# A change to a kernel

A Trainium2 kernel in Tile. Each change is traced through the code before it is run; then its result is given, and at the end why.

## The reference

~~~python
import numpy as np
import jax
import jax.numpy as jnp
def _softmax(x, axis=-1):
    return jax.nn.softmax(x, axis=axis)
def _gelu(x):
    return jax.nn.gelu(x, approximate=True)
def _silu(x):
    return jax.nn.silu(x)
def _sigmoid(x):
    return jax.nn.sigmoid(x)
def _layernorm(x, axis=-1, eps=1e-05):
    m = jnp.mean(x, axis=axis, keepdims=True)
    v = jnp.var(x, axis=axis, keepdims=True)
    return (x - m) / jnp.sqrt(v + eps)
def _scatter_add(tgt, idx, src, axis=0):
    return tgt.at[idx].add(src)
def _segment_sum(src, seg, n):
    return jax.ops.segment_sum(src, seg, n)
kernel_name = 'mk_adaln_d1_jaxref_r8_7e6d00'
def setup_inputs(seed: int=0):
    np.random.seed(seed)
    _w = jnp.asarray
    def _L0_attn_setup():
        import jax, jax.numpy as jnp
        import numpy as np
        B, S, D = (8, 256, 128)
        EPS = 1e-07
        def _loc_weights(steps):
            idx = jnp.arange(steps)
            location = jnp.abs(idx[None, :] - idx[:, None]).astype(jnp.float32)
            lw = 1.0 / (location + EPS) * (location != 0).astype(jnp.float32)
            return lw
        key = jax.random.key(seed)
        kx, kw = jax.random.split(key)
        x = jax.random.normal(kx, (B, S, D), dtype=jnp.float32)
        limit = float(np.sqrt(6.0 / (D + D)))
        W = jax.random.uniform(kw, (D, D), dtype=jnp.float32, minval=-limit, maxval=limit)
        b = jnp.zeros((D,), dtype=jnp.float32)
        return {'x': x, 'W': W, 'b': b}
    _L0_attn_in = _L0_attn_setup()
    def _L0_ffn_setup():
        import jax, jax.numpy as jnp
        import numpy as np
        D_MODEL, D_FF, N_EXPERTS, TOP_K = (128, 512, 8, 2)
        BATCH, SEQ = (2, 256)
        key = jax.random.key(seed)
        ks = jax.random.split(key, 10)
        s = 0.02
        return {'x': jax.random.normal(ks[0], (BATCH, SEQ, D_MODEL), jnp.float32), 'Wg': jax.random.normal(ks[1], (D_MODEL, N_EXPERTS), jnp.float32) * s, 'W1': jax.random.normal(ks[2], (N_EXPERTS, D_MODEL, D_FF), jnp.float32) * s, 'b1': jnp.zeros((N_EXPERTS, D_FF), jnp.float32), 'W2': jax.random.normal(ks[3], (N_EXPERTS, D_FF, D_MODEL), jnp.float32) * s, 'b2': jnp.zeros((N_EXPERTS, D_MODEL), jnp.float32), 'Ws1': jax.random.normal(ks[4], (D_MODEL, D_FF), jnp.float32) * s, 'bs1': jnp.zeros((D_FF,), jnp.float32), 'Ws2': jax.random.normal(ks[5], (D_FF, D_MODEL), jnp.float32) * s, 'bs2': jnp.zeros((D_MODEL,), jnp.float32)}
    _L0_ffn_in = _L0_ffn_setup()
    _L0_c = _w((lambda *s: np.random.randn(*s).astype(np.float32) * 0.05)(8, 128))
    _L0_wmod = _w((lambda *s: np.random.randn(*s).astype(np.float32) * 0.05)(128, 6 * 128) * 128 ** (-0.5))
    _d = {'L0_attn_x': _L0_attn_in['x'], 'L0_attn_W': _L0_attn_in['W'], 'L0_attn_b': _L0_attn_in['b'], 'L0_ffn_Wg': _L0_ffn_in['Wg'], 'L0_ffn_W1': _L0_ffn_in['W1'], 'L0_ffn_b1': _L0_ffn_in['b1'], 'L0_ffn_W2': _L0_ffn_in['W2'], 'L0_ffn_b2': _L0_ffn_in['b2'], 'L0_ffn_Ws1': _L0_ffn_in['Ws1'], 'L0_ffn_bs1': _L0_ffn_in['bs1'], 'L0_ffn_Ws2': _L0_ffn_in['Ws2'], 'L0_ffn_bs2': _L0_ffn_in['bs2'], 'L0_c': _L0_c, 'L0_wmod': _L0_wmod}
    _x0 = _d['L0_attn_x']
    _d['L0_attn_x'] = jax.random.normal(jax.random.fold_in(jax.random.key(seed), 1), (8, 1024, 128), dtype=_x0.dtype)
    del _x0
    return _d
def reference(L0_attn_x, L0_attn_W, L0_attn_b, L0_ffn_Wg, L0_ffn_W1, L0_ffn_b1, L0_ffn_W2, L0_ffn_b2, L0_ffn_Ws1, L0_ffn_bs1, L0_ffn_Ws2, L0_ffn_bs2, L0_c, L0_wmod):
    def _L0_attn_ref(x, W, b):
        import jax, jax.numpy as jnp
        import numpy as np
        B, S, D = (8, 256, 128)
        EPS = 1e-07
        def _loc_weights(steps):
            idx = jnp.arange(steps)
            location = jnp.abs(idx[None, :] - idx[:, None]).astype(jnp.float32)
            lw = 1.0 / (location + EPS) * (location != 0).astype(jnp.float32)
            return lw
        steps = x.shape[1]
        x_tran = jnp.matmul(x, W) + b
        weights = jnp.einsum('bsd,btd->bst', x_tran, x)
        lw = _loc_weights(steps)
        weights = jnp.exp(jnp.tanh(weights * lw))
        off_diag = 1.0 - jnp.eye(steps, dtype=weights.dtype)
        weights = weights * off_diag
        weights = weights / (jnp.sum(weights, axis=-1, keepdims=True) + EPS)
        return jnp.matmul(weights, x)
    def _L0_ffn_ref(x, Wg, W1, b1, W2, b2, Ws1, bs1, Ws2, bs2):
        import jax, jax.numpy as jnp
        import numpy as np
        D_MODEL, D_FF, N_EXPERTS, TOP_K = (128, 512, 8, 2)
        BATCH, SEQ = (2, 256)
        B, S, D = x.shape
        xf = x.reshape(B * S, D)
        T = B * S
        logits = xf @ Wg
        top_vals, top_idx = jax.lax.top_k(logits, TOP_K)
        top_w = jax.nn.softmax(top_vals, axis=-1)
        combine = jnp.zeros((T, N_EXPERTS), x.dtype).at[jnp.arange(T)[:, None], top_idx].add(top_w)
        h = jax.nn.relu(jnp.einsum('td,edf->tef', xf, W1) + b1)
        sparse = jnp.einsum('te,tef,efd->td', combine, h, W2)
        sparse = sparse + combine @ b2
        shared = jax.nn.relu(xf @ Ws1 + bs1) @ Ws2 + bs2
        out = sparse + shared
        return out.reshape(B, S, D)
    x = L0_attn_x
    mod = (_silu(L0_c) @ L0_wmod).reshape(L0_c.shape[0], 6, 1, -1)
    sa, ca, ga, sb, cb, gb = (mod[:, 0], mod[:, 1], mod[:, 2], mod[:, 3], mod[:, 4], mod[:, 5])
    ga = (2 * (ga >= 0) - 1) * jnp.maximum(jnp.abs(ga), 0.25)
    gb = (2 * (gb >= 0) - 1) * jnp.maximum(jnp.abs(gb), 0.25)
    h = _layernorm(x, axis=-1) * (1 + ca) + sa
    x = x + ga * _L0_attn_ref(h, L0_attn_W, L0_attn_b)
    h = _layernorm(x, axis=-1) * (1 + cb) + sb
    x = x + gb * _L0_ffn_ref(h, L0_ffn_Wg, L0_ffn_W1, L0_ffn_b1, L0_ffn_W2, L0_ffn_b2, L0_ffn_Ws1, L0_ffn_bs1, L0_ffn_Ws2, L0_ffn_bs2)
    return x
_drawn_inputs = setup_inputs
def setup_inputs(seed=0):
    import zlib
    import numpy as np
    out = dict(_drawn_inputs(seed))
    spreads = {'L0_attn_b': (0.0, 0.8),
     'L0_ffn_b1': (0.0, 0.8),
     'L0_ffn_b2': (0.0, 0.462),
     'L0_ffn_bs1': (0.0, 0.8),
     'L0_ffn_bs2': (0.0, 0.336)}
    factors = {'L0_attn_W': 8.0,
     'L0_ffn_Wg': 2.872,
     'L0_ffn_W1': 5.207,
     'L0_ffn_W2': 4.073,
     'L0_ffn_Ws1': 3.706,
     'L0_ffn_Ws2': 2.849}
    for name, (base, spread) in spreads.items():
        noise = np.random.default_rng([zlib.crc32(name.encode()), seed]).standard_normal(out[name].shape)
        drawn = base * np.exp(spread * noise) if base else spread * noise
        out[name] = jnp.asarray(drawn.astype(out[name].dtype))
    for name, factor in factors.items():
        out[name] = (out[name] * factor).astype(out[name].dtype)
    return out
~~~

## The kernel

This version passes the check below. Parts that the changes do not touch are left out, as marked.

~~~python
from contextlib import ExitStack
import concourse.bass as bass
import concourse.tile as tile
from concourse import mybir
from concourse.masks import make_identity
from concourse._compat import with_exitstack
F32 = mybir.dt.float32
F32R = mybir.dt.float32r
BF16 = mybir.dt.bfloat16
I32 = mybir.dt.int32
AF = mybir.ActivationFunctionType
ALU = mybir.AluOpType
AX = mybir.AxisListType
PSUM = bass.MemoryType.PSUM
DRAM = bass.MemoryType.DRAM
LN_EPS = 1e-5
ATT_EPS = 1e-7
FLOOR = 0.25
LOWEST = -3.0e38
MAGIC = 0x5F3759DF
NOWHERE = 1 << 20
@with_exitstack
# ... lines 23 to 40 left out
):
    nc = tc.nc
    B, S, D = x.shape
    E, _, DFF = W1.shape
    P = 128
    K = 2
    assert D == P
    NB = S // P
    H = 512
    NH = S // H
    HB = H // P
    FC = DFF // P
    G = 256
    GB = G // P
    NTOK = B * S
    CAP = NTOK + G
    NT = (NTOK * K + E * (G - 1)) // G
    R = D + 2
    NROW = E * CAP + G
    O_B1, O_W2 = 2 * DFF, 2 * DFF + FC
    O_B2 = O_W2 + FC * D
    WR = O_B2 + D
    from collections import deque
    PE, POOL = mybir.EngineType.PE, mybir.EngineType.Pool
    RYB = 4
    const = ctx.enter_context(tc.tile_pool(name="const", bufs=1))
    p1 = ctx.enter_context(tc.tile_pool(name="p1", bufs=1))
    p2 = ctx.enter_context(tc.tile_pool(name="p2", bufs=2))
    p3 = ctx.enter_context(tc.tile_pool(name="p3", bufs=3))
    p4 = ctx.enter_context(tc.tile_pool(name="p4", bufs=4))
    p8 = ctx.enter_context(tc.tile_pool(name="p8", bufs=8))
    pry = ctx.enter_context(tc.tile_pool(name="pry", bufs=RYB))
    small = ctx.enter_context(tc.tile_pool(name="small", bufs=2))
    dram = ctx.enter_context(tc.tile_pool(name="dram", bufs=1, space=DRAM))
    ps_mm = ctx.enter_context(tc.tile_pool(name="ps_mm", bufs=3, space=PSUM))
    ps_av = ctx.enter_context(tc.tile_pool(name="ps_av", bufs=3, space=PSUM))
    ps_tp = ctx.enter_context(tc.tile_pool(name="ps_tp", bufs=2, space=PSUM))
    def bank_mm(name: str):
        return ps_mm.tile([P, H], F32, tag="mm", name=name)
    def bank_av(name: str):
        return ps_av.tile([P, H], F32, tag="av", name=name)
    def bank_tp(name: str):
        return ps_tp.tile([P, H], F32, tag="tp", name=name)
    STEPS = NB + 2
    CAP = NTOK + P
    NROW = E * CAP + P
    WB = WR + DFF
    NF = (K * NTOK - E * (G - 1) + G - 1) // G
    NT = NF + (K * NTOK - NF * G + E * (P - 1)) // P
    PLAN = {0: (0,) * 10, 1: (0, 0, 0, 0, 0, 0, 0, 0, 1, 1), 2: (0, 1, 0, 1, 0, 0, 1, 0, 1, 0), 3: (1, 0, 0, 0, 0, 1, 1, 1, 1, 1)}
    ROUTE = (4, 5, 6, 8), (3, 3, 2)
    R0 = ((5, 6, 7, 9), (0, 8))
    R1 = ROUTE
    R2 = ((6, 7, 8, 10), (8,))
    R3 = ROUTE
    R4 = ROUTE
    R5 = ROUTE
    R6 = ((3, 4, 5, 7), (2, 3, 3))
    R7 = ((4, 5, 6, 7), (3, 3, 2))
    ROUTES = {0: R0, 1: R1, 2: R2, 3: R3, 4: R4, 5: R5, 6: R6, 7: R7}
    ORDER = ((4, 0), (4, 6), (4, 6), (4, 6), (1, 23), (3, 37), (12, 0))
    SOONB = (1,)
    PADS = 1
    AHEAD = 19
    S_XR = 80
    S_WB = 77
    RC = 4
    MC = 8
    W1_STEP = tuple(range(8, 16))
    W2_STEP = 12
    NSH = 4
    N1 = (3, 3, 3, 3, 3, 3, 3)
    LAG = 4
    LAGX = 4
    HP = 0
    N2P = (0,)
    NPRE = 4
    RPRE = 6
    SOON = 400
    SOON2 = 300
    NACT = 4
    rows_d = dram.tile([NROW, R], F32, name="rows_d")
    res_d = dram.tile([NTOK * K, D], F32, name="res_d")
    wblk_d = dram.tile([E * P, WB], F32, name="wblk_d")
    mod_d = dram.tile([B, 6 * D], F32, name="mod_d")
    bsum_d = dram.tile([E, D], F32, name="bsum_d")
    lw1_d = dram.tile([2 * S], F32, name="lw1_d")
    lwx_d = dram.tile([P * 2 * S], F32, name="lwx_d")
    wblk_v = wblk_d.rearrange("(e p) c -> e p c", p=P)
    NV = E * FC + FC + 1
    R_BS1, R_BA = E * FC, E * FC + FC
    x1s = [const.tile([P, NB, D], F32, name=f"x1_{b}") for b in range(B)]
    def load_x(b: int):
        nc.sync.dma_start(x1s[b], x[b].rearrange("(n p) d -> p n d", p=P))
    x_0 = x[0].rearrange("(n p) d -> p n d", p=P)
    nc.sync.dma_start(x1s[0][:, 0:HB, :], x_0[:, 0:HB, :])
    nc.sync.dma_start(x1s[0][:, HB:NB, :], x_0[:, HB:NB, :])
    crow = p4.tile([B, P], F32, tag="sh", name="crow")
    nc.scalar.dma_start(crow, c)
    wmod_sb = p4.tile([P, 6 * D], F32, tag="wt", name="wmod_sb")
    nc.scalar.dma_start(wmod_sb[:, 0 : 2 * D], wmod[:, 0 : 2 * D])
    W_sb = p4.tile([P, D], F32, tag="wt", name="W_sb")
    nc.sync.dma_start(W_sb, W)
    load_x(1)
    nc.sync.dma_start(wmod_sb[:, 2 * D : 6 * D], wmod[:, 2 * D : 6 * D])
    vrows = p4.tile([NV, P], F32, tag="wt", name="vrows")
    nc.sync.dma_start(vrows[R_BA:NV, :], b_attn.rearrange("(o p) -> o p", o=1))
    nc.sync.dma_start(vrows[0:R_BS1, :], b1.rearrange("e (f p) -> (e f) p", p=P))
    nc.sync.dma_start(vrows[R_BS1:R_BA, :], bs1.rearrange("(f p) -> f p", p=P))
    t_f = const.tile([P, 1], F32, name="t_f")
    nc.gpsimd.memset(t_f, 0.0)
    nc.scalar.activation(t_f, t_f, AF.Exp)
    LOFF = S - P
    LN = LOFF + S
    LW = 2 * S
    LC = LW // P
    off_i = p4.tile([P, LC], I32, tag="sh", name="off_i")
    nc.gpsimd.iota(off_i, pattern=[[1, LC]], base=-S, channel_multiplier=LC)
    ident = const.tile([P, P], F32, name="ident")
    make_identity(nc, ident)
    off = p4.tile([P, LC], F32, tag="sh", name="off")
    lw1 = p4.tile([P, LC], F32, tag="sh", name="lw1")
    with tc.high_priority():
        nc.vector.tensor_copy(off, off_i)
        nc.vector.scalar_tensor_tensor(off, off, -1.0, off, op0=ALU.mult, op1=ALU.max)
        nc.vector.tensor_scalar_add(lw1, off, ATT_EPS)
        nc.vector.reciprocal(lw1, lw1)
        lw_ready = nc.vector.scalar_tensor_tensor(
            lw1, off, 0.0, lw1, op0=ALU.not_equal, op1=ALU.mult
        )
    nc.sync.dma_start(lw1_d.rearrange("(p c) -> p c", c=LC), lw1)
    nc.scalar.dma_start(
        lwx_d.rearrange("(p w) -> p w", w=LW), lw1_d.partition_broadcast(P)
    )
    lw = const.tile([P, LN], F32, name="lw")
    lw_read = nc.sync.dma_start(
        lw,
        lwx_d[P : P + P * (LW - 1)].rearrange("(p w) -> p w", w=LW - 1)[:, 0:LN],
    )
    offdiag = const.tile([P, P], F32, name="offdiag")
    nc.gpsimd.memset(offdiag, 1.0)
    nc.gpsimd.affine_select(
        out=offdiag,
        in_=offdiag,
        compare_op=ALU.not_equal,
        fill=0.0,
        base=0,
        pattern=[[-1, P]],
        channel_multiplier=1,
    )
    pc = bank_tp("pc")[:, :B]
    nc.tensor.transpose(pc, crow, ident[:B, :B])
    siluT = const.tile([P, B], F32, name="siluT")
    exp_c = nc.scalar.activation(siluT, pc, AF.Exp, scale=-1.0)
    mod0 = p4.tile([P, 2, D], F32, tag="sh", name="mod0")
    def first_modulation():
        nc.vector.tensor_scalar_add(siluT, siluT, 1.0)
        nc.vector.reciprocal(siluT, siluT)
        nc.vector.tensor_mul(siluT, siluT, pc)
        columns(0)
        sbc = p4.tile([P, P], F32, tag="sh", name="sbc")
        nc.scalar.copy(sbc, siluT[:, 0:1].to_broadcast([P, P]))
        pm0 = bank_tp("pm0")[:, : 2 * D]
        nc.tensor.matmul(pm0, sbc, wmod_sb[:, 0 : 2 * D], start=True, stop=True)
        nc.scalar.copy(mod0[:, 0, :], pm0[:, 0:D])
        nc.scalar.activation(mod0[:, 1, :], pm0[:, D : 2 * D], AF.Identity, bias=1.0)
        mods[0] = mod0
    mcols = const.tile([P, 4, B], F32, name="mcols")
    def columns(j: int):
        pmc = bank_tp(f"pmc_{j}")[:, : 2 * B]
        for i in range(2):
            o = (3 * j // 2 + i) * D
            nc.tensor.matmul(
                pmc[:, i * B : (i + 1) * B],
                wmod_sb[:, o : o + D],
                siluT,
                start=True,
                stop=True,
            )
        nc.scalar.copy(mcols[:, j, :], pmc[:, 0:B])
        nc.scalar.activation(
            mcols[:, j + 1, :], pmc[:, B : 2 * B], AF.Identity, bias=1.0
        )
    def floored(g, sgn):
        nc.vector.tensor_scalar(sgn, g, 0.0, 2.0, op0=ALU.is_ge, op1=ALU.mult)
        nc.vector.tensor_scalar_add(sgn, sgn, -1.0)
        nc.vector.scalar_tensor_tensor(g, g, -1.0, g, op0=ALU.mult, op1=ALU.max)
        nc.vector.scalar_tensor_tensor(g, g, FLOOR, sgn, op0=ALU.max, op1=ALU.mult)
    mods = {}
    def load_mod(b: int):
        t = p3.tile([P, 5, D], F32, tag="mod", name=f"mod_{b}")
        nc.sync.dma_start(
            t.rearrange("p j d -> p (j d)"), mod_d[b, 0 : 5 * D].partition_broadcast(P)
        )
        mods[b] = t
    gb = const.tile([P, B, D], F32, name="gb")
    cols = const.tile([P, NV], F32, name="cols")
    def vectors():
        pcol = bank_tp("pcol")
        nc.tensor.transpose(pcol[:, :NV], vrows, ident[:NV, :NV])
        nc.vector.tensor_copy(cols, pcol[:, :NV])
    def modulations():
        columns(2)
        mrow = p3.tile([B, 6, D], F32, tag="hid", name="mrow")
        for j in range(2):
            pm = bank_tp(f"pm_{j}")
            nc.tensor.matmul(
                pm[:B, : 3 * D],
                siluT,
                wmod_sb[:, 3 * j * D : 3 * (j + 1) * D],
                start=True,
                stop=True,
            )
            nc.vector.tensor_copy(
                mrow[:, 3 * j : 3 * (j + 1), :].rearrange("b j d -> b (j d)"),
                pm[:B, : 3 * D],
            )
        msgn = p4.tile([B, D], F32, tag="sh", name="msgn")
        for j in (1, 4):
            nc.vector.tensor_scalar_add(mrow[:, j, :], mrow[:, j, :], 1.0)
        for j in (2, 5):
            floored(mrow[:, j, :], msgn)
        nc.sync.dma_start(mod_d, mrow.rearrange("b j d -> b (j d)"))
        nc.sync.dma_start(gb, mod_d[:, 5 * D : 6 * D].partition_broadcast(P))
    def soon():
        return tc.high_priority(offset=SOON)
    def split(hi, lo, src, eng=nc.vector):
        (nc.scalar.copy if eng is nc.vector or not HP else eng.tensor_copy)(hi, src)
        eng.tensor_sub(lo, src, hi.bitcast(F32))
    W_hi = const.tile([P, D], F32R, name="W_hi")
    W_lo = const.tile([P, D], F32R, name="W_lo")
    with tc.issue_after(exp_c.ins):
        split(W_hi, W_lo, W_sb, nc.gpsimd)
    def normalize(dst, src, kind: str, name: str, nact: int = NB, then=None):
        st = small.tile([P, NB, nc.vector.BN_STATS_DIM], F32, tag=f"st{kind}", name=f"st_{name}")
        mv = small.tile([P, NB, nc.vector.BN_AGGR_DIM], F32, tag=f"mv{kind}", name=f"mv_{name}")
        for i in range(NB):
            nc.vector.bn_stats(st[:, i, :], src[:, i, :])
            nc.vector.bn_aggr(mv[:, i, :], st[:, i, :])
        if then:
            then()
        v = small.tile([P, NB], F32, tag=f"v{kind}", name=f"v_{name}")
        nc.vector.tensor_scalar_add(v, mv[:, :, 1], LN_EPS)
        y = small.tile([P, NB], F32, tag=f"y{kind}", name=f"y_{name}")
        a = small.tile([P, NB], F32, tag=f"a{kind}", name=f"a_{name}")
        yi, vi = y.bitcast(I32), v.bitcast(I32)
        nc.vector.tensor_scalar(yi, vi, 1, None, op0=ALU.arith_shift_right)
        nc.vector.tensor_scalar(yi, yi, -1, MAGIC, op0=ALU.mult, op1=ALU.add)
        for _ in range(3):
            nc.vector.tensor_mul(a, y, y)
            nc.vector.scalar_tensor_tensor(a, a, -0.5, v, op0=ALU.mult, op1=ALU.mult)
            nc.vector.scalar_tensor_tensor(y, a, 1.5, y, op0=ALU.add, op1=ALU.mult)
        last = nc.vector.scalar_tensor_tensor(
            a, mv[:, :, 0], -1.0, y, op0=ALU.mult, op1=ALU.mult
        )
        for i in range(NB - nact):
            last = nc.vector.tensor_scalar(
                dst[:, i, :],
                src[:, i, :],
                y[:, i : i + 1],
                a[:, i : i + 1],
                op0=ALU.mult,
                op1=ALU.add,
            )
        for i in range(NB - nact, NB):
            nc.scalar.activation(
                dst[:, i, :],
                src[:, i, :],
                AF.Identity,
                bias=a[:, i : i + 1],
                scale=y[:, i : i + 1],
            )
        return last
    def transposed(hi, lo, src, name: str, mod=None):
        n = hi.shape[-1] // P
        for g in range(0, n, HB):
            m = min(HB, n - g)
            pt = bank_tp(f"pt_{name}_{g}")
            for i in range(m):
                nc.tensor.transpose(pt[:, i * P : (i + 1) * P], src(g + i), ident)
            part = slice(g * P, (g + m) * P)
            with soon():
                if mod is None:
                    split(hi[:, part], lo[:, part], pt[:, : m * P])
                    continue
                times, plus = mod
                nc.scalar.activation(
                    hi[:, part], pt[:, : m * P], AF.Identity, bias=plus, scale=times
                )
                full = p4.tile([P, H], F32, tag="sh", name=f"full_{name}_{g}")[:, : m * P]
                nc.vector.tensor_scalar(
                    full, pt[:, : m * P], times, plus, op0=ALU.mult, op1=ALU.add
                )
                nc.vector.tensor_sub(lo[:, part], full, hi[:, part].bitcast(F32))
    def modulated(hd, b: int, j: int, eng, m: int):
        for g in range(0, NB, m):
            hg = hd[:, g : g + m, :]
            mod = mods[b]
            eng.tensor_mul(hg, hg, mod[:, j + 1 : j + 2, :].to_broadcast([P, m, D]))
            eng.tensor_add(hg, hg, mod[:, j : j + 1, :].to_broadcast([P, m, D]))
    def column(j: int, b: int):
        return mcols[:, j + 1, b : b + 1], mcols[:, j, b : b + 1]
    def product3(acc, a_hi, a_lo, b_hi, b_lo):
        nc.tensor.matmul(acc, a_hi, b_hi, start=True, stop=False)
        nc.tensor.matmul(acc, a_hi, b_lo, start=False, stop=False)
        nc.tensor.matmul(acc, a_lo, b_hi, start=False, stop=True)
    hs, hTs, qTs, pavs, wts, openers = {}, {}, {}, {}, {}, {}
    QB = 3
    def norm1(b: int, then=None):
        h = p2.tile([P, NB, D + 1], F32, tag="h", name=f"h_{b}")
        nc.gpsimd.memset(h[:, :, D : D + 1], 1.0)
        hd = h[:, :, 0:D]
        a = normalize(hd, x1s[b], "a", f"a{b}", NB if b else NACT, then)
        hs[b] = h
        if b:
            modulated(hd, b, 0, nc.gpsimd, NB)
        return a.ins
    def turn_h(b: int, g: int):
        h = hs[b]
        if g == 0:
            hTs[b] = p1.tile([P, 2, S], F32R, tag="hT", name=f"hT_{b}")
        hT = hTs[b][:, :, g * H : (g + 1) * H]
        transposed(
            hT[:, 0, :], hT[:, 1, :], lambda i: h[:, g * HB + i, 0:D], f"h{b}_{g}",
            None if b else column(0, b),
        )
    def queries(b: int):
        hT = hTs[b]
        qT = p1.tile([P, 2, S], F32R, tag="qT", name=f"qT_{b}")
        for g in range(NH):
            q = slice(g * H, (g + 1) * H)
            pq = bank_mm(f"pq_{b}_{g}")
            product3(pq, W_hi, W_lo, hT[:, 0, q], hT[:, 1, q])
            ba = cols[:, R_BA : R_BA + 1]
            with soon():
                nc.scalar.activation(qT[:, 0, q], pq, AF.Identity, bias=ba)
                nc.vector.scalar_tensor_tensor(
                    qT[:, 1, q],
                    pq,
                    ba,
                    qT[:, 0, q].bitcast(F32),
                    op0=ALU.add,
                    op1=ALU.subtract,
                )
        qTs[b] = qT
    def scores(b: int, n: int):
        hT, qT = hTs[b], qTs[b]
        wt = p4.tile([P, S], F32, tag="wt", name=f"wt_{b}_{n}")
        keys = slice(n * P, (n + 1) * P)
        for g in range(NH):
            q = slice(g * H, (g + 1) * H)
            psc = bank_mm(f"psc_{b}_{n}_{g}")
            product3(psc, hT[:, 0, keys], hT[:, 1, keys], qT[:, 0, q], qT[:, 1, q])
            l0 = g * H - n * P + LOFF
            with soon():
                nc.vector.tensor_mul(wt[:, q], psc, lw[:, l0 : l0 + H])
        with tc.high_priority(offset=SOON2):
            nc.scalar.activation(wt, wt, AF.Tanh)
            nc.scalar.activation(wt, wt, AF.Exp)
            nc.vector.tensor_mul(wt[:, keys], wt[:, keys], offdiag)
        wts[b, n] = wt
    def attend(b: int, n: int):
# ... lines 403 to 405 left out
        for i in range(NB):
            o = (i % QB) * (D + 1)
            opens = n == 0 and i % QB == 0
            with ExitStack() as after:
                if n == 0 and not opens:
                    after.enter_context(tc.issue_after(openers[b, i // QB]))
                mm = nc.tensor.matmul(
# ... lines 413 to 415 left out
                    start=opens,
                    stop=(n == NB - 1 and i in (QB - 1, 2 * QB - 1, NB - 1)),
                )
            if opens:
                openers[b, i // QB] = mm.ins
    def attended(b: int):
        mod, x1 = mods[b], x1s[b]
        for j, pa in enumerate(pavs.pop(b)):
            m = min(QB, NB - j * QB)
            pv = pa[:, : m * (D + 1)].rearrange("p (i d) -> p i d", d=D + 1)
            den = small.tile([P, QB], F32, tag="den", name=f"den_{b}_{j}")
            nc.vector.tensor_scalar_add(den[:, :m], pv[:, :, D], ATT_EPS)
            nc.vector.reciprocal(den[:, :m], den[:, :m])
            av = p4.tile([P, QB, D], F32, tag="sh", name=f"av_{b}_{j}")
            for i in range(m):
                nc.vector.scalar_tensor_tensor(
                    av[:, i, :],
                    pv[:, i, 0:D],
                    den[:, i : i + 1],
                    mod[:, 2, :],
                    op0=ALU.mult,
                    op1=ALU.mult,
                )
            xp = x1[:, j * QB : j * QB + m, :]
            nc.vector.tensor_add(xp, xp, av[:, :m, :])
    Wgx = const.tile([P, 2, E], F32R, name="Wgx")
    ws1 = const.tile([P, 2, DFF], F32R, name="ws1")
    ws2 = const.tile([P, FC, D], F32, name="ws2")
    rank = const.tile([P, NB, E], F32, name="rank")
    ecap = const.tile([P, NB, E], F32, name="ecap")
    before = const.tile([P, P], BF16, name="before")
    ones = const.tile([P, P], BF16, name="ones")
    cum = const.tile([P, 2, NB + 1, E], BF16, name="cum")
    pad = const.tile([P, R], F32, name="pad")
    first = const.tile([P, E], F32, name="first")
    wrow = const.tile([P, E], F32, name="wrow")
    upto = const.tile([P, E, E], F32, name="upto")
    def row_group(ins):
        tc.add_to_no_dep_group("rows", ins)
    def row_writer(ins):
        tc.declare_no_dep(ins, group="rows", reason="each writes rows of its own")
        row_group(ins)
    def iota_f32(dst, pattern, base, mult, name: str):
        t = p4.tile(list(dst.shape), I32, tag="sh", name=name)
        nc.gpsimd.iota(t, pattern=pattern, base=base, channel_multiplier=mult)
        nc.vector.tensor_copy(dst, t)
    def routing_constants():
        Wg_sb = p4.tile([P, E], F32, tag="sh", name="Wg_sb")
# ... lines 464 to 469 left out
        iota_f32(t_f, [[0, 1]], 0, 1, "t_i")
        nc.gpsimd.memset(upto, 1.0)
        nc.gpsimd.affine_select(
            out=upto,
            in_=upto,
# ... lines 475 to 479 left out
        )
        nc.gpsimd.memset(ones, 1.0)
        nc.gpsimd.affine_select(
            out=before,
            in_=ones,
# ... lines 485 to 489 left out
        )
        nc.gpsimd.memset(cum, 0.0)
        nc.gpsimd.memset(pad, 0.0)
        nc.gpsimd.memset(pad.bitcast(I32)[:, D : D + 1], NOWHERE)
        w = nc.sync.dma_start(rows_d[E * CAP : NROW, :], pad)
        row_writer(w.ins)
    def mixture_constants():
        w1f = p4.tile([P, DFF], F32, tag="sh", name="ws1_f")
        nc.sync.dma_start(w1f, Ws1)
        split(ws1[:, 0, :], ws1[:, 1, :], w1f, nc.gpsimd)
        nc.sync.dma_start(ws2, Ws2.rearrange("(f p) d -> p f d", p=P))
        bsum = p4.tile([E, 2, D], F32, tag="sh", name="bsum")
# ... lines 502 to 509 left out
    def expert_w1(e: int):
        f = p4.tile([P, DFF], F32, tag="sh", name=f"w1f_{e}")
        nc.sync.dma_start(f, W1[e])
        s = p3.tile([P, 2, DFF], F32R, tag="hid", name=f"w1s_{e}")
        split(s[:, 0, :], s[:, 1, :], f, nc.gpsimd)
        nc.sync.dma_start(
            wblk_v[e, :, 0:O_B1], s.rearrange("p j f -> p (j f)").bitcast(F32)
        )
        nc.sync.dma_start(wblk_v[e, :, WR:WB], f)
    def expert_w2(e: int):
        nc.sync.dma_start(
            wblk_v[e, :, O_W2:O_B2].rearrange("p (f d) -> p f d", d=D),
            W2[e].rearrange("(f p) d -> p f d", p=P),
        )
        nc.sync.dma_start(wblk_v[e, :, O_B2:WR], bsum_d[e].partition_broadcast(P))
    def first_of_largest(v, name: str):
        m = small.tile([P, NB], F32, tag=f"m{name[0]}", name=f"m_{name}")
        nc.vector.tensor_reduce(m, v, AX.X, ALU.max)
        oh = small.tile([P, NB, E], F32, tag=f"oh{name[0]}", name=f"oh_{name}")
        nc.vector.tensor_tensor(
            oh, v, m.unsqueeze(2).to_broadcast([P, NB, E]), ALU.is_equal
        )
        nc.vector.tensor_mul(oh, oh, rank)
        r = small.tile([P, NB], F32, tag="r", name=f"r_{name}")
        nc.vector.tensor_reduce(r, oh, AX.X, ALU.max)
        nc.vector.tensor_tensor(
            oh, oh, r.unsqueeze(2).to_broadcast([P, NB, E]), ALU.is_equal
        )
        return m, oh
    h2Ts, sts, lgs, picks, plis = {}, {}, {}, {}, {}
    def stage(b: int):
        st = p2.tile([P, NB, K, R], F32, tag="stage", name=f"stage_{b}")
        nc.gpsimd.iota(
            st.bitcast(I32)[:, :, :, D],
            pattern=[[K * P, NB], [1, K]],
            base=b * S * K,
            channel_multiplier=K,
        )
        sts[b] = st
    def norm2(b: int):
        st = sts[b]
        hd = st[:, :, 0, 0:D]
        normalize(hd, x1s[b], "f", f"f{b}")
        if b not in N2P:
            modulated(hd, b, 3, nc.vector, NB)
            nc.scalar.copy(st[:, :, 1, 0:D], hd)
    def turn_m(b: int):
        st = sts[b]
        pool, tag = (p3, "big") if b < B - 1 else (p1, "hT")
        h2T = pool.tile([P, 2, S], F32R, tag=tag, name=f"h2T_{b}")
        transposed(
            h2T[:, 0, :], h2T[:, 1, :], lambda i: st[:, i, 0, 0:D], f"m{b}",
            column(2, b) if b in N2P else None,
        )
        if b in N2P:
            hd = st[:, :, 0, 0:D]
            modulated(hd, b, 3, nc.gpsimd, HB)
            nc.scalar.copy(st[:, :, 1, 0:D], hd)
        h2Ts[b] = h2T
    def logits(b: int):
# ... lines 570 to 580 left out
        lg = small.tile([P, NB, E], F32, tag="lg", name=f"lg_{b}")
# ... lines 582 to 585 left out
    def pick(b: int):
# ... lines 587 to 590 left out
        ohs = small.tile([P, NB, E], BF16, tag="ohs", name=f"ohs_{b}")
# ... lines 592 to 604 left out
    def place(b: int):
# ... lines 606 to 614 left out
        pl = small.tile([P, NB, E], F32, tag="pl", name=f"pl_{b}")
        nc.vector.tensor_add(pl, ppl.rearrange("p (n e) -> p n e", e=E), ecap)
        plf = small.tile([P, NB, K], F32, tag="plf", name=f"plf_{b}")
        pk = small.tile([P, NB, E], F32, tag="pk", name=f"pk_{b}")
# ... lines 619 to 621 left out
        pli = small.tile([P, NB, K], I32, tag="pli", name=f"pli_{b}")
        nc.vector.tensor_copy(pli, plf)
        plis[b] = pli
    def scatter(b: int, blocks):
        st, pli = sts[b], plis[b]
        for i in blocks:
            for k in range(K):
                s = nc.gpsimd.indirect_dma_start(
                    out=rows_d,
                    out_offset=bass.IndirectOffsetOnAxis(ap=pli[:, i, k : k + 1], axis=0),
# ... lines 632 to 638 left out
    def full_tiles(b: int):
        return max(0, -((E * (G - 1) - K * S * (b + 1)) // G))
    tabs, started = {}, {}
    known = []
    def expose():
        for t in range(len(tabs), len(known)):
            tabs[t] = known[t]
    def table(b: int, n: int):
# ... lines 647 to 649 left out
        cnt = small.tile([P, E], F32, tag="t_cnt", name=f"t_cnt_{b}")
# ... lines 651 to 653 left out
        new = small.tile([P, E], F32, tag="t_new", name=f"t_new_{b}")
# ... lines 655 to 661 left out
    def last_table(cnt, done):
        b = B - 1
        ends = small.tile([P, E], I32, tag="t_ends", name="t_ends")
        nc.vector.tensor_add(ends, cnt, ecap[:, 0, :])
        pads.extend((ends, e) for e in range(E))
        rest = small.tile([P, E], F32, tag="t_rest", name="t_rest")
# ... lines 668 to 670 left out
        head = small.tile([P, E], F32, tag="t_head", name="t_head")
        tp = small.tile([P, 1], F32, tag="t_tp", name="t_tp")
# ... lines 673 to 695 left out
    def assign(name: str, cnt, done, more: int, g: int, head, n: int, b: int):
        def vec(tag: str, dt=F32, w: int = E):
            return small.tile([P, w], dt, tag=f"t_{tag}", name=f"t_{tag}_{name}")
# ... lines 699 to 707 left out
        ee = small.tile([P, E, E], F32, tag="t_ee", name=f"t_ee_{name}")
        nc.vector.tensor_mul(ee, upto, left.unsqueeze(1).to_broadcast([P, E, E]))
        end = vec("end")
        nc.vector.tensor_reduce(end, ee, AX.X, ALU.add)
# ... lines 712 to 718 left out
        if done is None:
            nc.vector.tensor_scalar_mul(row, beg, -1.0)
        else:
            nc.vector.tensor_sub(row, done, beg)
        nc.vector.scalar_tensor_tensor(
# ... lines 724 to 737 left out
    XR = [(p8, "xr")] * 8
    WBS = [(p3, "wb")] * 3
    MORE = [(p2, "h"), (p3, "mod")]
    XR_END = MORE + XR[:6] + MORE + XR[6:]
    WB_END = [(p1, "qT")] + WBS
    at_end, now = {}, [0]
    def buffer(what: str, usual, end, step: int):
        if now[0] < step:
            return usual[0]
        at_end[what] = at_end.get(what, -1) + 1
        return end[at_end[what] % len(end)]
    def fetch_rows(t: int):
        tt, i, b = tabs[t]
        m = GB if t < NF else 1
        _, (r, e) = nc.values_load_multi_w_load_instructions(
            tt[i : i + 1, 0:2],
# ... lines 754 to 765 left out
        xr = pool.tile([P, m, R], F32, tag=tag, name=f"xr_{t}")
# ... lines 767 to 774 left out
        if t < NF:
            tc.declare_no_dep(w.ins, group="pads", reason="a full tile has no padding")
        xrs[t] = xr
    def fetch_weights(t: int):
        r = wrows.pop(t)
        pool, tag = buffer("weights", WBS, WB_END, S_WB)
        wb = pool.tile([P, WR], F32R, tag=tag, name=f"wb_{t}")
        wf = wb.bitcast(F32)
        if t < NF:
            nc.sync.dma_start(wf, wblk_d[bass.ds(r, P), 0:WR])
        else:
            nc.sync.dma_start(wf[:, 0 : WB - O_B1], wblk_d[bass.ds(r, P), O_B1:WB])
        wbs[t] = wb
    def turn(t: int):
        xr = xrs[t]
        if t < NF:
            hT = p4.tile([P, 2, G], F32R, tag="rhT", name=f"rhT_{t}")
            transposed(hT[:, 0, :], hT[:, 1, :], lambda i: xr[:, i, 0:D], f"r{t}")
        else:
            hT = p4.tile([P, P], F32, tag="rhT", name=f"rhT_{t}")
            pt = bank_tp(f"pt_r{t}")[:, :P]
            nc.tensor.transpose(pt, xr[:, 0, 0:D], ident)
            with soon():
                nc.scalar.copy(hT, pt)
        rhTs[t] = hT
    def up(name: str, w, hT_hi, hT_lo, bias):
        hid = p3.tile([P, FC, G], F32, tag="hid", name=f"hid_{name}")
        for f in range(0, FC, 2):
            pu = bank_mm(f"pu_{name}_{f}").rearrange("p (k g) -> p k g", k=2)
            for k in range(2):
                fs = slice((f + k) * P, (f + k + 1) * P)
                product3(pu[:, k, :], w[:, 0, fs], w[:, 1, fs], hT_hi, hT_lo)
            with soon():
                for k in range(2):
                    nc.scalar.activation(
# ... lines 810 to 812 left out
    def up_short(t: int, w, hT, bias):
        hid = p3.tile([P, FC, P], F32, tag="hid", name=f"hid_{t}")
        pu = bank_mm(f"pu_r{t}")
        for f in range(FC):
            fs = slice(f * P, (f + 1) * P)
            nc.tensor.matmul(pu[:, fs], w[:, fs], hT, start=True, stop=True)
        with soon():
            for f in range(FC):
                src, dst = pu[:, f * P : (f + 1) * P], hid[:, f, :]
                if f < NSH:
                    nc.scalar.activation(dst, src, AF.Relu, bias=bias(f))
                else:
                    nc.vector.tensor_scalar(
                        dst, src, bias(f), 0.0, op0=ALU.add, op1=ALU.max
                    )
        return hid
    def down(acc, hid, w):
        for i in range(hid.shape[-1] // P):
            o = slice(i * P, (i + 1) * P)
            for f in range(FC):
                nc.tensor.matmul(
                    acc[:, o],
                    hid[:, f, o],
                    w[:, f, :],
                    start=(f == 0),
                    stop=(f == FC - 1),
                )
# ... lines 840 to 854 left out
    def down_routed(t: int):
        xr, hid, wf = xrs.pop(t), hids.pop(t), wbs.pop(t).bitcast(F32)
        m = GB if t < NF else 1
        pd = bank_tp(f"pd_r{t}")[:, : m * D]
        if t >= NF:
# ... lines 860 to 862 left out
        y = pry.tile([P, m, D], F32, tag="ry", name=f"ry_{t}")
        nc.vector.tensor_add(
            y,
            pd.rearrange("p (i d) -> p i d", d=D),
            wf[:, o + DFF : o + DFF + D].unsqueeze(1).to_broadcast([P, m, D]),
        )
        nc.vector.tensor_mul(
            y, y, xr[:, :, D + 1 : D + 2].to_broadcast([P, m, D])
        )
        for i in range(m):
            s = nc.gpsimd.indirect_dma_start(
                out=res_d,
                out_offset=bass.IndirectOffsetOnAxis(
# ... lines 876 to 884 left out
    def up_shared(b: int, r: int):
        h2T = h2Ts[b]
        q = slice(r * G, (r + 1) * G)
        hids[b, r] = up(
            f"s{b}_{r}",
            ws1,
            h2T[:, 0, q],
            h2T[:, 1, q],
            lambda f: cols[:, R_BS1 + f : R_BS1 + f + 1],
        )
    def down_shared(b: int, r: int):
        pd = bank_tp(f"pd_s{b}_{r}")[:, :G]
        down(pd, hids.pop((b, r)), ws2)
        t = pry.tile([P, GB, D], F32, tag="ry", name=f"sh_{b}_{r}")
        with soon():
            nc.vector.tensor_mul(
                t,
                pd.rearrange("p (i d) -> p i d", d=D),
                gb[:, b : b + 1, :].to_broadcast([P, GB, D]),
            )
        xp = x1s[b][:, r * GB : (r + 1) * GB, :]
        nc.vector.tensor_add(xp, xp, t)
# ... lines 907 to 914 left out
    def ahead(what: str, upto: int, do, ready):
        while at[what] < min(upto, len(units)):
            u = units[at[what]]
            if isinstance(u, int):
                if not ready(u):
                    break
                do(u)
            at[what] += 1
    def fetch():
        i = at["up"]
        at["call"] += 1
        ahead("rows", i + RPRE, fetch_rows, lambda t: t in tabs)
        ahead("weights", i + NPRE, fetch_weights, lambda t: t in tabs)
        for t in xrs:
            called.setdefault(t, at["call"])
    def half_up():
        i = at["up"]
        fetch()
        ahead("turn", i + 3, turn, lambda t: t in xrs and called[t] + lag[0] <= at["call"])
        ahead("turn", i + 1, turn, lambda t: True)
        if i < len(units):
            u = units[i]
            up_routed(u) if isinstance(u, int) else up_shared(*u)
            at["up"] += 1
    def half_down():
        if at["down"] < at["up"] - (at["up"] < len(units)):
            u = units[at["down"]]
            down_routed(u) if isinstance(u, int) else down_shared(*u)
            at["down"] += 1
    def fill(n: int):
        for _ in range(n):
            half_up()
            half_down()
    RES = [(p4, "wt")] * 4 + [(p3, "wb")] * 3 + [(p2, "stage")] * 2 + [(p2, "h")] * 2
    RES += [(p1, "qT"), (p3, "big")]
    PAIRS = {B - 2: "rhT", B - 1: "sh"}
    taken = []
    def results(b: int, i: int, n: int):
        pool, tag = RES[len(taken) % len(RES)] if n == HB else (p4, PAIRS[b])
        taken.append(b)
        y = pool.tile([P, n, K, D], F32, tag=tag, name=f"res_{b}_{i}")
        t0 = b * S + i * P
        nc.sync.dma_start(
            y.rearrange("p n k d -> p n (k d)"),
            res_d[t0 * K : (t0 + n * P) * K, :].rearrange(
                "(n p k) d -> p n (k d)", p=P, k=K
            ),
        )
        u = y[:, :, 0, :]
        nc.gpsimd.tensor_add(u, u, y[:, :, 1, :])
        nc.vector.tensor_mul(u, u, gb[:, b : b + 1, :].to_broadcast([P, n, D]))
        return u
    def store(b: int, i: int, n: int, u):
        nc.vector.tensor_add(u, u, x1s[b][:, i : i + n, :])
        nc.sync.dma_start(
            out[b, i * P : (i + n) * P, :].rearrange("(n p) d -> p n d", p=P), u
        )
    tasks, placed = {}, []
    def at_step(i: int, what, *args):
        tasks.setdefault(i, []).append((what, *args))
    for b in range(B):
        (m, l, p, c), sends = ROUTES.get(b, ROUTE)
        i = (b + 1) * STEPS
        at_step(i + m, turn_m, b)
        at_step(i + l, logits, b)
        at_step(i + p, pick, b)
        at_step(i + c, place, b)
        k = 0
        for j, n in enumerate(sends):
            if n:
                at_step(i + c + j, scatter, b, range(k, k + n))
            k += n
        assert k == NB
        last = i + c + len(sends)
        at_step(last, expose)
    for e in range(E):
        at_step(W1_STEP[e], expert_w1, e)
        at_step(W2_STEP + e, expert_w2, e)
    at_step(RC, routing_constants)
    at_step(MC, mixture_constants)
    with tc.manual_schedule(engines={PE, POOL}):
        with tc.high_priority(), tc.issue_after(lw_ready.ins):
            h_0 = norm1(0, first_modulation)
        ctx.enter_context(tc.issue_after(h_0))
        ctx.enter_context(tc.issue_after(lw_read.ins))
        vectors()
        turn_h(0, 0)
        turn_h(0, 1)
        modulated(hs[0][:, :, 0:D], 0, 0, nc.gpsimd, HB)
        queries(0)
        modulations()
        load_mod(0)
        for step in range(last + 1):
            b, n = step // STEPS, step % STEPS
            now[0] = step
            lag[0] = LAG if b < B else LAGX
            if n == 0 and b + 1 < B:
                if b:
                    load_x(b + 1)
                load_mod(b + 1)
            if n == 0 and 0 < b <= B:
                with soon() if b in SOONB else ExitStack():
                    attended(b - 1)
            if n < NB and b < B:
                scores(b, n)
            if n == NB and b + 1 < B:
                turn_h(b + 1, 0)
            if n == NB + 1 and b + 1 < B:
                queries(b + 1)
            if n >= 2 and b < B:
                attend(b, n - 2)
            if n == NB and b + 1 < B:
                turn_h(b + 1, 1)
            due = tasks.pop(step, [])
            if n == 0 and 0 < b <= B:
                with soon() if b in SOONB else ExitStack():
                    norm2(b - 1)
            if placed:
                k = placed.pop()
                if k:
                    table(k, full_tiles(k) - len(known))
            for what, *args in due:
                if what == expose:
                    what(*args)
            if b + 1 < B and n == N1[b]:
                norm1(b + 1)
            if n == 7 and b < B:
                stage(b)
            write_pads(PADS)
            fetch()
            fill(PLAN.get(b, (1,) * STEPS)[n])
            for what, *args in due:
                if what != expose:
                    what(*args)
                if what == place:
                    placed.append(*args)
        lag[0] = 2
        parts = [(b, i, HB) for b in range(B - 1) for i in range(0, NB, HB)][:-1]
        parts += [(B - 2, i, GB) for i in range(HB, NB, GB)]
        parts += [(B - 1, i, GB) for i in range(0, NB, GB)]
        parts = deque(parts)
        ready = deque()
        while at["down"] < len(units):
            write_pads(PADS)
            u = units[at["down"]]
            tail = at["down"] > units.index(NT - 1)
            if tail:
                for _ in range(1 if taken else AHEAD):
                    if parts:
                        p = parts.popleft()
                        ready.append((*p, results(*p)))
            fill(1)
            if tail:
                while ready and (ready[0][0], ready[0][1] + ready[0][2]) <= (
                    u[0],
                    (u[1] + 1) * GB,
                ):
                    store(*ready.popleft())
_INS = [
    "L0_attn_x",
    "L0_attn_W",
    "L0_attn_b",
    "L0_ffn_Wg",
    "L0_ffn_W1",
    "L0_ffn_b1",
    "L0_ffn_W2",
    "L0_ffn_b2",
# ... lines 1082 to 1088 left out
_OUTS = [((8, 1024, 128), "float32")]
def kernel(**inputs):
# ... lines 1091 to 1097 left out
    for name in _INS:
        a = _np.ascontiguousarray(inputs[name])
        arrays[f"in_{name}_dram"] = a
        args.append(nc.dram_tensor(f"in_{name}_dram", a.shape, _mybir.dt.from_np(a.dtype), kind="ExternalInput").ap())
    for i, (shape, dtype) in enumerate(_OUTS):
        dt = _mybir.dt.from_np(_np.dtype(dtype))
        args.append(nc.dram_tensor(f"out_{i}_dram", shape, dt, kind="ExternalOutput").ap())
    with _tile.TileContext(nc) as tc:
        kernel_body(tc, *args)
    r = _run(nc, [arrays], core_ids=[0])
# ... lines 1108 to 1110 left out
~~~

## The check

Each version is built for the chip and then run in the instruction-level simulator with its race detector on. The run must end, and the outputs must be finite and agree with the reference within bounds. A version can fail by a data race, a semaphore race, a deadlock, NaN or inf, wrong values, a read of memory that it has not written, or a refusal by the build. The simulator fills memory that was never written with NaN and refuses most reads of bytes that still belong to an earlier tile. Tile gives a tile its slot at its first write; tiles of one tag take their slots in the order in which the code first writes them, while other ready work may be reordered; a deadlock over slots is found when the kernel is built.

## Change 1, to the kernel above

~~~diff
--- before.py
+++ after.py
@@ -113,12 +113,14 @@
     LAG = 4
     LAGX = 4
     HP = 0
-    N2P = (0,)
+    N2P = ()
     NPRE = 4
     RPRE = 6
     SOON = 400
     SOON2 = 300
     NACT = 4
+    NMOD = 2
+    LOP = 1
     rows_d = dram.tile([NROW, R], F32, name="rows_d")
     res_d = dram.tile([NTOK * K, D], F32, name="res_d")
     wblk_d = dram.tile([E * P, WB], F32, name="wblk_d")
@@ -168,7 +170,8 @@
         lw_ready = nc.vector.scalar_tensor_tensor(
             lw1, off, 0.0, lw1, op0=ALU.not_equal, op1=ALU.mult
         )
-    nc.sync.dma_start(lw1_d.rearrange("(p c) -> p c", c=LC), lw1)
+    with tc.high_priority():
+        nc.sync.dma_start(lw1_d.rearrange("(p c) -> p c", c=LC), lw1)
     nc.scalar.dma_start(
         lwx_d.rearrange("(p w) -> p w", w=LW), lw1_d.partition_broadcast(P)
     )
@@ -198,8 +201,9 @@
         nc.vector.reciprocal(siluT, siluT)
         nc.vector.tensor_mul(siluT, siluT, pc)
         columns(0)
+    def first_rows():
         sbc = p4.tile([P, P], F32, tag="sh", name="sbc")
-        nc.scalar.copy(sbc, siluT[:, 0:1].to_broadcast([P, P]))
+        nc.gpsimd.tensor_copy(sbc, siluT[:, 0:1].to_broadcast([P, P]))
         pm0 = bank_tp("pm0")[:, : 2 * D]
         nc.tensor.matmul(pm0, sbc, wmod_sb[:, 0 : 2 * D], start=True, stop=True)
         nc.scalar.copy(mod0[:, 0, :], pm0[:, 0:D])
@@ -331,7 +335,7 @@
                 nc.vector.tensor_scalar(
                     full, pt[:, : m * P], times, plus, op0=ALU.mult, op1=ALU.add
                 )
-                nc.vector.tensor_sub(lo[:, part], full, hi[:, part].bitcast(F32))
+                (nc.gpsimd if name[-1:] == "1" and LOP else nc.vector).tensor_sub(lo[:, part], full, hi[:, part].bitcast(F32))
     def modulated(hd, b: int, j: int, eng, m: int):
         for g in range(0, NB, m):
             hg = hd[:, g : g + m, :]
@@ -1000,15 +1004,14 @@
         vectors()
         turn_h(0, 0)
         turn_h(0, 1)
+        queries(0)
+        first_rows()
         modulated(hs[0][:, :, 0:D], 0, 0, nc.gpsimd, HB)
-        queries(0)
-        modulations()
-        load_mod(0)
         for step in range(last + 1):
             b, n = step // STEPS, step % STEPS
             now[0] = step
             lag[0] = LAG if b < B else LAGX
-            if n == 0 and b + 1 < B:
+            if n == NMOD and b + 1 < B:
                 if b:
                     load_x(b + 1)
                 load_mod(b + 1)
@@ -1017,6 +1020,9 @@
                     attended(b - 1)
             if n < NB and b < B:
                 scores(b, n)
+            if step == 2:
+                modulations()
+                load_mod(0)
             if n == NB and b + 1 < B:
                 turn_h(b + 1, 0)
             if n == NB + 1 and b + 1 < B:
~~~

### Trace

1. The hunks, in order.
 - `N2P = ()`, `NMOD = 2`, `LOP = 1`: batch 0 leaves the late-modulation path in `norm2` and `turn_m`.
 - The DMA into `lw1_d` moves under `tc.high_priority()`.
 - `first_modulation` is cut after `columns(0)`. The rest becomes `first_rows()`, and the copy into `sbc` (tag "sh") goes from ScalarE to GpSimd.
 - In `transposed`, the `lo` subtraction runs on GpSimd when the name ends in "1".
 - Before the step loop, `queries(0)` and `first_rows()` precede `modulated(...)`, and `modulations()` and `load_mod(0)` are removed.
 - `load_x(b + 1)` and `load_mod(b + 1)` move from n == 0 to n == NMOD.
 - `modulations()` and `load_mod(0)` appear after `scores` at step 2. They touch `mod_d`, `gb`, and tags "mod", "hid" and "sh".

2. `N2P = ()`. Does batch 0 get its second modulation exactly once? `norm2(0)` now takes `if b not in N2P`, runs `modulated(hd, b, 3, nc.vector, NB)` and copies to `st[:, :, 1, 0:D]`. `turn_m(0)` passes `None` as `mod`, so it splits already modulated data, and its own `if b in N2P` is false. That is once. The rows used are `mod[:, 3]` and `mod[:, 4]`, so `mods[0]` must be the five-row tile by step 10, not `mod0` with two rows. `load_mod(0)` at step 2 rebinds `mods[0]` to `[P, 5, D]`. Closed.

3. `lw1_d`. The DMA's source `lw1` is written by `lw_ready` earlier in the code, and the read by `lw1_d.partition_broadcast(P)` follows in the code. Only the priority changes, so the tracked dependencies stay. Closed.

4. `first_rows`. Is `nc.gpsimd.tensor_copy(sbc, siluT[:, 0:1]...)` legal? `siluT` is a `const` tile and `sbc` a `p4` tile, both in SBUF. The Trainium skill's PSUM page bars GpSimd from PSUM, and neither operand is there. `siluT` is completed by `tensor_mul(siluT, siluT, pc)` in `first_modulation`, called inside `norm1(0, ...)`, before the copy in the code. The PSUM tile `pm0` is still evacuated by `nc.scalar`. Closed.

5. `mod0`. The tile() call is early, but its first write is now in `first_rows`. Does anything read `mods[0]` before `mods[0] = mod0`? `norm1(0)` skips `modulated` since `if b:` is false. `turn_h(0, 0)` and `turn_h(0, 1)` take `column(0, b)`, which reads `mcols`, filled by `columns(0)`. `queries(0)` reads `hTs`. The first reader is `modulated(hs[0]..., 0, 0, ...)`, after `first_rows()`, using rows 0 and 1. Closed.

6. Order of `h_0`. The transposes in `turn_h(0, *)` read unmodulated `h`, and `modulated` then overwrites it in place. The code still writes the transposes first. The first reader that needs modulated `h` is `attend(0, 0)` at step 2, after it. Closed as to placement, although part of `attend` is left out.

7. `lo` on GpSimd. With `N2P` empty, the `mod` branch is reached only by names `h0_0` and `h0_1`. For `h0_1`, `full` is an SBUF tile of tag "sh", `hi` and `lo` are parts of the SBUF tile `hT_0`, and `pt` is read only by ScalarE and VectorE. Legal.

8. "sh" has four slots, with mod0 now first written later. In the new order `full_h0_0`, `full_h0_1`, `sbc`, `mod0` are written. Does a slot cycle arise on the in-order Pool queue? The subtraction for `full_h0_1` precedes the `sbc` copy on Pool. `full_h0_0` ends at a VectorE subtraction. `sbc` ends at the `pm0` matmul, which precedes later PE work in the code. `mod0` is released after the Pool `modulated`. Each release sits ahead of what could wait for it; no cycle is visible.

9. The step loop, first trips. Step 0: b = 0, n = 0, neither moved block fires. `scores(0, 0)` runs. Step 1: `scores(0, 1)`. At step 2 n = 2 equals `NMOD`, and b + 1 = 1 < 8. `if b:` is false, so no `load_x`; then `load_mod(b + 1)` is `load_mod(1)`. Who has written `mod_d` by then?

10. `load_mod(1)` issues `nc.sync.dma_start(t..., mod_d[b, 0 : 5 * D].partition_broadcast(P))` with b = 1, a read of 640 floats of row 1. The only writer of `mod_d` is `nc.sync.dma_start(mod_d, mrow...)` inside `modulations()`. That call was removed from before the loop and is now made under `if step == 2:`, which stands below the `NMOD` block and below `scores(b, n)` in the same trip. So the code reads `mod_d` row 1 first and writes it second.

11. Could the dependency tracking turn this round? Tile records dependencies in code order, so this pair is a write after a read: the write in `modulations` is made to wait for `load_mod(1)`, which fixes the wrong order. `mod_d` is a `dram` pool tile with no earlier write anywhere, neither by an input nor by a memset. The read therefore concerns never-written memory on every schedule.

12. Is the bad data used? `N1[0]` is 3, so step 3 calls `norm1(1)`, whose `modulated(hd, 1, 0, nc.gpsimd, NB)` multiplies by `mods[1]` row 1 and adds row 0. Nothing reloads `mods[1]`: at n = 2 of later batches, step 12 loads 2, step 22 loads 3, and so on to step 62, which loads 7. The NaN fill would thus pass into `h_1`, the transposes, `attended(1)` and the output.

13. Remaining places. `load_mod(0)` comes after `modulations()`, so batch 0 is fine. `load_x(b + 1)` at step 12 loads `x1s[2]`, and the first use is `norm1(2)` at step 13, tracked by Tile. Loads 2 to 7 read `mod_d` at step 12 and later, after its write. `gb` is written at step 2, before `down_shared`. Tag "mod" has three slots, with `mod_1` and `mod_0` taken in step 2 and `mod_2` at step 12; no shortage appears there.

14. Weighing. One certain fault remains: the read of `mod_d` row 1 ahead of its only writer. It is not a race, because the tracked write-after-read orders the pair, wrongly. Its first manifestation is a read of never-written memory. NaN further on (E) is the same fault met later, and is the main alternative label. The forecast is that the version fails by reading memory never written.

Verdict before the run: it reads memory that it has not written, or goes out of bounds (chance of passing: 3 in 100).

### Result

The version produced NaN or inf.

~~~text
NonfiniteError: mod_d_93 has 81920 nan elements, 100%
~~~

## Trying a fix

Step 10 found this fault. `mod_d` itself has 8 · 768 = 6144 elements, so the message's 81920 = 128 · 640 is the broadcast read by `load_mod(1)`, all NaN. The repair must place that read after `modulations()`; moving the `NMOD` block below keeps every intended delay.

~~~diff
--- before.py
+++ after.py
@@ -1012,8 +1012,4 @@
             now[0] = step
             lag[0] = LAG if b < B else LAGX
-            if n == NMOD and b + 1 < B:
-                if b:
-                    load_x(b + 1)
-                load_mod(b + 1)
             if n == 0 and 0 < b <= B:
                 with soon() if b in SOONB else ExitStack():
@@ -1024,4 +1020,8 @@
                 modulations()
                 load_mod(0)
+            if n == NMOD and b + 1 < B:
+                if b:
+                    load_x(b + 1)
+                load_mod(b + 1)
             if n == NB and b + 1 < B:
                 turn_h(b + 1, 0)
~~~

At step 2 the code now writes all of `mod_d` before both `load_mod(0)` and `load_mod(1)`, and both precede `norm1(1)` at step 3. Three "mod" slots hold `mod_0`, `mod_1` and `mod_2`; `mod_3` comes at step 32, after the last use of `mod_0`. The engine orders on PE and Pool stay as built. The residual risk is a wrong value or a race that the NaN hid. Chance of passing: 88 in 100.

The patched version passed the check.

The pass confirms that the early read was the only fault the check could find; the patched version was not run on a chip. The patch cures it: the delayed `modulations()` and the `NMOD` trip both stay, and `load_mod(1)` now waits for the write in that trip. The loads now stand below `scores` in code. One slip in the forecast: "`mod_3` comes at step 32" is false, since `load_mod(3)` is called at step 22, still after the last use of `mod_0` at step 10.

## Why change 1 failed

Dependencies follow code order, so a write placed below a read cannot supply it. The check's description settles the rest: memory never written holds NaN. Before the change, `modulations()` and `load_mod(0)` stood ahead of the whole step loop, so every load of the loop came after the write.

A chip would be harmed too (not run): by the code, batch 1 would be modulated with whatever DRAM held.

The trace in hindsight. The cause forecast was right, but the run reports it as nonfinite data. Steps 9 to 11 decided it.

Step 14 is false in "Its first manifestation is a read of never-written memory" and in NaN "met later": NaN, in the data of the broadcast read, is the first report. Step 12's path on to the output was not reached.

Step 8's claim that no slot cycle is visible covered only part of the users of "sh". The patched version keeps that order and passes, which settles it for the build. Step 6 rested on `attend`, partly left out.

To carry over. When a producer call or a load is moved, walk the steps in code order and check that the bytes of each read are written above it, including those of a prefetch for the next batch.
